# A change to a kernel

A Trainium2 kernel in raw Bass. Each change is traced through the code before it is run; then its result is given, and at the end why.

## The inputs

From the reference program:

~~~python
kernel_name = 'mk_conv_seq_d4_conv_nhwc384_r4_cfc780'
~~~

The reference program's inputs, by name, type and shape:

~~~text
x: float32 [16, 56, 56, 96]
L0_conv_mask_matrix: float32 [1024, 1, 49, 49]
L0_conv_norm1_scale: float32 [96]
L0_conv_norm1_bias: float32 [96]
L0_conv_qkv_w: float32 [96, 288]
L0_conv_qkv_b: float32 [288]
L0_conv_rel_bias_table: float32 [169, 12]
L0_conv_proj_w: float32 [96, 96]
L0_conv_proj_b: float32 [96]
L0_conv_norm2_scale: float32 [96]
L0_conv_norm2_bias: float32 [96]
L0_conv_mlp_w1: float32 [96, 384]
L0_conv_mlp_b1: float32 [384]
L0_conv_mlp_w2: float32 [384, 96]
L0_conv_mlp_b2: float32 [96]
L1_conv_norm1_w: float32 [96]
L1_conv_norm1_b: float32 [96]
L1_conv_qkv_w: float32 [96, 288]
L1_conv_qkv_b: float32 [288]
L1_conv_rel_bias_table: float32 [169, 12]
L1_conv_proj_w: float32 [96, 96]
L1_conv_proj_b: float32 [96]
L1_conv_norm2_w: float32 [96]
L1_conv_norm2_b: float32 [96]
L1_conv_mlp_w1: float32 [96, 384]
L1_conv_mlp_b1: float32 [384]
L1_conv_mlp_w2: float32 [384, 96]
L1_conv_mlp_b2: float32 [96]
L2_conv_norm1_w: float32 [96]
L2_conv_norm1_b: float32 [96]
L2_conv_qkv_w: float32 [288, 96]
L2_conv_qkv_b: float32 [288]
L2_conv_rel_bias_table: float32 [169, 12]
L2_conv_proj_w: float32 [96, 96]
L2_conv_proj_b: float32 [96]
L2_conv_norm2_w: float32 [96]
L2_conv_norm2_b: float32 [96]
L2_conv_fc1_w: float32 [384, 96]
L2_conv_fc1_b: float32 [384]
L2_conv_fc2_w: float32 [96, 384]
L2_conv_fc2_b: float32 [96]
L3_conv_ln1_g: float32 [96]
L3_conv_ln1_b: float32 [96]
L3_conv_qkv_w: float32 [96, 288]
L3_conv_qkv_b: float32 [288]
L3_conv_proj_w: float32 [96, 96]
L3_conv_proj_b: float32 [96]
L3_conv_rpb_table: float32 [169, 4]
L3_conv_ln2_g: float32 [96]
L3_conv_ln2_b: float32 [96]
L3_conv_fc1_w: float32 [96, 384]
L3_conv_fc1_b: float32 [384]
L3_conv_ln3_g: float32 [384]
L3_conv_ln3_b: float32 [384]
L3_conv_fc2_w: float32 [384, 96]
L3_conv_fc2_b: float32 [96]
~~~

## The kernel

This version passes the check below. Parts that the changes do not touch are left out, as marked.

~~~python
import numpy as np
import concourse.bass as bass
from concourse import mybir
from contextlib import ExitStack
F32 = mybir.dt.float32
ALU = mybir.AluOpType
ACT = mybir.ActivationFunctionType
AX = mybir.AxisListType
B, H, W, C = 16, 56, 56, 96
WS, SHIFT = 7, 3
N = WS * WS
NWR = H // WS
PAIRS_IMG = NWR * NWR // 2
ROW2 = 64
TOK = ROW2 + WS * WS
PAIR = 2 * N
IMGS = 4
GROUPS = B // IMGS
NP = IMGS * PAIRS_IMG
QUAD = 4
NQ = NP // QUAD
HID = 4 * C
HC = HID // 128
LAYERS = 4
EPS = 1e-5
HEADS = [12, 12, 12, 4]
KEYROW = 3 * N
TABLE = 2 * WS - 1
SQUARES = 4 * QUAD * PAIR
SHIFTS = (2 * 12 + 4) * N
ROOM = SQUARES + HC * QUAD * PAIR
KEYS_A, KEYS_B = 2 * N + 25, 2 * N + 24
WIDE_A, WIDE_B = 3 * QUAD * 9, 2 * QUAD * 9
FIRST = 3 * PAIRS_IMG
GRP = 32
P = 128
LAYER_COLS = 2 * P + C
# ... lines 38 to 53 left out
    def __init__(self, index, count, offset=0, pairs=0, pair_count=None):
        self.base, self.count, self.offset = index, count, offset
        self.pairs, self.pair_count = pairs, pair_count
        self.static = isinstance(index, int)
    def __add__(self, d):
        return Unit(self.base, self.count, self.offset + d, self.pairs, self.pair_count)
    def __sub__(self, d):
        return self + -d
    def pair(self, d):
        return Unit(self.pairs, self.pair_count, self.offset * QUAD + d)
    @property
    def index(self):
        return self.base + self.offset
    @property
    def done(self):
        return self.count + self.offset + 1
# ... lines 70 to 74 left out
    tokens = [*range(N), *range(ROW2, TOK), *range(N, ROW2)]
# ... lines 76 to 78 left out
    cuts = (slice(0, WS), slice(WS, 2 * WS - SHIFT), slice(2 * WS - SHIFT, None))
# ... lines 80 to 89 left out
VALUE_HEADS = {12: [5 * m + c for c in range(5) for m in range(3 if c < 2 else 2)], 4: [0, 2, 1, 3]}
def index_of_bias():
    at = np.stack(np.meshgrid(np.arange(WS), np.arange(WS), indexing="ij")).reshape(2, -1)
    rel = at[:, :, None] - at[:, None, :] + WS - 1
    return rel[0] * TABLE + rel[1]
def to_windows(x):
    x = np.roll(x, (-SHIFT, -SHIFT), axis=(1, 2)).reshape(GROUPS, IMGS, NWR, WS, 4, 2, WS, C)
    return x.transpose(0, 5, 3, 6, 1, 2, 4, 7).reshape(GROUPS, PAIR, NP * C)
def from_windows(y):
    y = y.reshape(GROUPS, 2, WS, WS, IMGS, NWR, 4, C).transpose(0, 4, 5, 2, 6, 1, 3, 7)
    return np.roll(y.reshape(B, H, W, C), (SHIFT, SHIFT), axis=(1, 2))
# ... lines 101 to 104 left out
    qkv, p, m1, m2, last, gains, bias = [], [], [], [], [], [], []
# ... lines 106 to 122 left out
        rows = np.zeros((P, HEADS[l] * N), np.float32)
# ... lines 124 to 133 left out
def build(nc, d, x_in, out, vs):
    ctx = ExitStack()
    with ctx:
        def sb(name, shape):
            return ctx.enter_context(nc.sbuf_tensor(name, shape, F32))
        def sem(name):
            return ctx.enter_context(nc.semaphore(name))
# ... lines 141 to 144 left out
        vpe = sb("vpe", [PAIR, NP])
        nmr = sb("nmr", [PAIR, NP])
# ... lines 147 to 149 left out
        bst = sb("bst", [PAIR, 4, QUAD, 6])
        agg = sb("agg", [PAIR, 4, QUAD, 2])
        isum = sb("isum", [PAIR, IMGS])
        imean = sb("imean", [PAIR, IMGS])
        ivar = sb("ivar", [PAIR, IMGS])
        irstd = sb("irstd", [PAIR, IMGS])
        ident = sb("ident", [P, P])
        turn = sb("turn", [TOK, TOK])
        kmask = sb("kmask", [P, 3])
        average = sb("average", [PAIR, PAIR])
        wqkv = sb("wqkv", [C + 1, LAYERS * LAYER_COLS])
        wp = sb("wp", [C + 1, LAYERS, C])
        w1 = sb("w1", [C + 1, LAYERS, HID])
        w2 = sb("w2", [P, LAYERS, HC, C])
        c2 = sb("c2", [P, LAYERS, C])
        gb = sb("gb", [C, LAYERS, 4])
        gb3 = sb("gb3", [P, 2, HC])
        w3 = sb("w3", [P, HC, C + 1])
        bias = [sb(f"bias{l}", [P, 1 if l == 0 else 4, HEADS[l] * N]) for l in range(LAYERS)]
        xn = sb("xn", [PAIR, QUAD, C])
        hT = sb("hT", [C + 1, QUAD, 2, N])
        QT = sb("QT", [P, 2, QUAD, PAIR])
        room = sb("room", [P, ROOM])
        S = sb("S", [TOK, QUAD, 12 * N])
        mx = sb("mx", [TOK, QUAD, 12])
        PT = sb("PT", [KEYS_A, 4, 5, PAIR])
# ... lines 176 to 181 left out
        OT = sb("OT", [C + 1, QUAD, PAIR])
        xn4 = sb("xn4", [PAIR, 2, QUAD, C])
        h4 = sb("h4", [C + 1, 2, QUAD, PAIR])
        G = sb("G", [P, 2, HC, QUAD * PAIR])
# ... lines 186 to 190 left out
        masked_bias = G[0:TOK, :, :, :].rearrange("p a b c -> p (a b c)")[:, 0:QUAD * 12 * N].rearrange(
            "p (s h n) -> p s h n", s=QUAD, h=12)
        Kbd = room[:, 0:2 * QUAD * 2 * KEYROW].rearrange("p (s j w a n) -> p s j w a n", s=2, j=QUAD, w=2, a=3)
        G2 = room[:, SQUARES:SQUARES + HC * QUAD * PAIR].rearrange("p (c q) -> p c q", c=HC)
        Gs = QT[:, :, :, :].rearrange("p s j q -> p s (j q)")
        shift3 = room[:, SHIFTS:SHIFTS + HC * P].rearrange("p (c q) -> p c q", c=HC)
        share3 = room[:, SHIFTS + HC * P:SHIFTS + (HC + 1) * P]
        Kfull = room[:, 0:2 * QUAD * PAIR].rearrange("p (s j n) -> p s j n", s=2, j=QUAD)
        mask4 = G[:, 0, 0, 0:4 * N].rearrange("p (a b) -> p a b", a=4)
        ps = ctx.enter_context(nc.psum_tensor("ps", [P, 8, 512], F32))
        s_const = sem("const_loaded")
        s_braw = sem("bias_raw_loaded")
        s_tab = sem("bias_tables_ready")
        s_memset = sem("pads_set")
        s_x = sem("x_loaded")
# ... lines 206 to 208 left out
        s_out = sem("x_stored")
# ... lines 210 to 223 left out
        (x_bn, x_agg, x_mv), (a_bn, a_agg, a_mv), (m_bn, m_agg, m_mv) = (
            [sem(f"{when}_{what}") for what in ("bn_stats_done", "bn_aggr_done", "mean_var_kept")]
            for when in ("load", "attention", "mlp"))
        s_chain = sem("norm_chain")
        s_nm = sem("norm_mean_ready")
        s_avg = sem("average_done")
        s_pow = sem("image_rstd_ready")
        s_nmr = sem("image_shift_ready")
# ... lines 232 to 235 left out
        m_xn, m_c2, m_t, m_h, m_w1, m_g, m_w2, m_res = (sem(n) for n in (
            "mlp_xn_ready", "mlp_bias_added", "mlp_xnT_done", "mlp_hT_ready", "mlp_w1_done",
            "mlp_gelu_ready", "mlp_w2_done", "mlp_residual_done"))
        l_sq, l_half, l_sum, l_mv, l_m2, l_var, l_vp, l_pow = (sem(n) for n in (
            "ln3_squares_ready", "ln3_two_parts_added", "ln3_squares_added", "ln3_moments_kept",
            "ln3_mean_squared", "ln3_var_ready", "ln3_var_eps", "ln3_rstd"))
        s_w3 = sem("ln3_weights_scaled")
        s_w3ps = sem("ln3_weight_sums_done")
        block = ctx.enter_context(nc.Block())
        def scores_of(nh, s):
            wide = KEYROW if nh == 12 else N
            return ps[0:TOK, 0:4, wide * (s % 2):wide * (s % 2 + 1)]
        PT_BANK = 4
        O_BANK, Z_BANK, X_BANK = 5, 6, 7
# ... lines 250 to 252 left out
        LAYER_WAITS = LAYERS * NP
        LAYER_QUADS = LAYERS * NQ
        RSTD_PHASES = 2 * LAYERS - 2
        def quad_steps(eng, base, body, full=4, first=0, last=NQ):
            skew, unroll = 2, 2
            pbase = base * QUAD if isinstance(base, int) else eng.snap(base * QUAD)
            for i in range(first - skew, first + full):
                body(Unit(0, base, i, 0, pbase), i, lambda d: first <= i + d < last)
            with eng.Fori(first + full, last - skew - unroll + 1, unroll) as r:
                n = eng.snap(base + r)
                r4 = eng.snap(r * QUAD)
                n4 = eng.snap(pbase + r4)
                nc.disable_value_cache = False
                for j in range(unroll):
                    body(Unit(r, n, j, r4, n4), j, lambda d: True)
                nc.disable_value_cache = True
            for i in range(last - skew, last + skew + 1):
                body(Unit(0, base, i, 0, pbase), i, lambda d: first <= i + d < last)
        def held_steps(eng, base):
            pbase = base * QUAD if isinstance(base, int) else eng.snap(base * QUAD)
            def step(body, i, **more):
                body(Unit(0, base, i, 0, pbase), i, lambda d: 0 <= i + d < NQ, **more)
            return step
        def rolled_steps(eng, base, body, last=NQ - 2):
            first, unroll = 4, 2
            pbase = eng.snap(base * QUAD)
            with eng.Fori(first, last - unroll + 1, unroll) as r:
                n = eng.snap(base + r)
                r4 = eng.snap(r * QUAD)
                n4 = eng.snap(pbase + r4)
                nc.disable_value_cache = False
                for j in range(unroll):
                    body(Unit(r, n, j, r4, n4), j, lambda d: True)
                nc.disable_value_cache = True
        def mlp_into_attention(of_mlp, mlp, of_att, attend):
            of_mlp(mlp, NQ - 2)
            of_att(attend, -2)
            of_mlp(mlp, NQ - 1)
            of_att(attend, -1, slots=(0, 1))
            of_mlp(mlp, NQ)
            of_att(attend, -1, slots=(2, 3))
            of_mlp(mlp, NQ + 1)
        def attention_into_mlp(of_att, attend, of_mlp, mlp):
            of_att(attend, NQ - 2)
            of_att(attend, NQ - 1)
            of_mlp(mlp, -2)
            of_att(attend, NQ, slots=(0, 1, 2))
            of_mlp(mlp, -1)
            of_att(attend, NQ, slots=(3,))
            of_mlp(mlp, 0)
            of_att(attend, NQ + 1)
            of_att(attend, NQ + 2)
            for i in range(1, 4):
                of_mlp(mlp, i)
        def fill(eng, layer):
            base, attend, _, enter, norm, _ = layer(0, 0)
            enter()
            norm()
            for i in (-2, -1):
                held_steps(eng, base)(attend, i)
        def all_layers(eng, layer, g):
            of_before = mlp_before = None
            for l in range(LAYERS):
                base, attend, mlp, enter, _, clear = layer(l, g)
                of = held_steps(eng, base)
                if l > 0:
                    enter()
                    clear()
                    mlp_into_attention(of_before, mlp_before, of, attend)
                else:
                    clear()
                for i in range(4):
                    of(attend, i)
                rolled_steps(eng, base, attend)
                attention_into_mlp(of, attend, of, mlp)
                rolled_steps(eng, base, mlp, NQ - 2 if l < LAYERS - 1 else NQ - 4)
                of_before, mlp_before = of, mlp
            for i in (NQ - 4, NQ - 3):
                of_before(mlp_before, i)
            base, attend, _, enter, _, _ = layer(0, eng.snap(g + 1))
            enter()
            mlp_into_attention(of_before, mlp_before, held_steps(eng, base), attend)
        def images_of(part):
            return (slice(0, IMGS - 1), slice(IMGS - 1, IMGS), slice(0, IMGS))[part]
        def norm_index(g, k, part):
            return g * 4 + 2 * k + part % 2
        def norm_bank(k, part):
            return X_BANK if k == 1 and part == 0 else O_BANK
        def early(l, i):
            return i.static and i.index < 0
        def turned_at(l, i):
            bank = (4 if i.index == -1 else 0) if early(l, i) else X_BANK
            return ps[0:C, bank, 0:QUAD * PAIR]
        def keys_at(l, i):
            return ps[0:P, 1 if early(l, i) else X_BANK, 0:QUAD * PAIR]
        def queries_at(l, i):
            return ps[0:P, 0 if early(l, i) else Z_BANK, 0:QUAD * PAIR]
        def qkv_at(l, j):
            return l * LAYER_COLS + j * P
        def blocks_of(nh, par, w):
            if nh == 4:
                v = Vl[:, par, w, :, :].rearrange("p a (m j n) -> p a m j n", m=2, j=QUAD)
                return [(PAIR, PAIR * m, 2 * m, v[:, :, m]) for m in range(2)]
            va = Va[:, par, w, :, :].rearrange("p a (m j n) -> p a m j n", m=3, j=QUAD)
            vb = Vb[:, par, w, :, :].rearrange("p a (m j n) -> p a m j n", m=2, j=QUAD)
            out = []
            for m in range(2):
                out.append((KEYS_A, 5 * N * m, 5 * m, va[:, :, m]))
                out.append((KEYS_B, 5 * N * m + KEYS_A, 5 * m + 2, vb[:, :, m]))
            out.append((PAIR, 10 * N, 10, va[0:PAIR, 0:2, 2]))
            return out
        def blocks_count(nh):
            return len(blocks_of(nh, 0, 0))
        def outputs_of(nh):
            n = C // nh + 1
            return ps[0:TOK, O_BANK, 0:QUAD * nh * n].rearrange("p (j h n) -> p j h n", j=QUAD, n=n)
        READS = {12: 6, 4: 2}
        GROUP_READS = 16 * sum(READS[nh] for nh in HEADS) * NQ // 2
        def spread_count(l, g, i, t):
            return g * GROUP_READS + 16 * sum(READS[nh] for nh in HEADS[0:l]) * NQ // 2 + (
                i.index - t + 2) * (8 * READS[HEADS[l]])
        def stand(eng):
            eng.sem_inc(s_stand, 1)
        def waits(eng):
            def wait(s, p):
                if not (p.static and p.index < 0):
                    eng.wait_ge(s, p.done)
            return wait
        def tokens(eng, g, store, s, first=0, last=IMGS, turn=0, turns=1):
            dram = out if store else x_in
            for image in range(first, last):
                if image % turns != turn:
                    continue
                at = slice(image * PAIRS_IMG, (image + 1) * PAIRS_IMG)
                far = dram[g, :, at.start * C:at.stop * C]
                near = x[:, (g % 2) * NP + at.start:(g % 2) * NP + at.stop, :].rearrange("p a c -> p (a c)")
                dst, src = (far, near) if store else (near, far)
                eng.dma_start(dst, src).then_inc(s, 16)
        def mask_quad(sp, g, q, slot):
            for w in range(2):
                at = (g * NP + q * QUAD) * N
                src = d["mask"][w, :, bass.ds(at, QUAD * N)]
                sp.dma_start(mask0[ROW2 * w:ROW2 * w + N, slot, :, :].rearrange("p a b -> p (a b)"), src).then_inc(s_mask[slot], 16)
        TOK_DMAS = IMGS
        HALF_DMAS = IMGS // 2
        n_const = [0]
        def load(eng, dst, src):
            eng.dma_start(dst, src).then_inc(s_const, 16)
            n_const[0] += 16
        STAGED = sum(HEADS[1:]) * N
        def stage(l):
            return room[:, sum(HEADS[1:l]) * N:sum(HEADS[1:l + 1]) * N]
        @block.sync
        def _(sp):
            nc.disable_value_cache = True
# ... lines 408 to 416 left out
            for g in range(GROUPS):
                for l in range(LAYERS):
# ... lines 419 to 435 left out
                            def part(dst, first, last, at, n):
                                src = bass.AP(vs.tensor, (par * PAIR + first) * (QUAD * 12 * 9) + at,
                                              [[QUAD * 12 * 9, last - first], [N * QUAD * 12 * 9, 2], [1, n]])
                                sp.dma_start(dst, src).then_inc(s_vb[par], 16)
# ... lines 440 to 462 left out
                    if l == 1 and g + 1 < GROUPS:
                        if g > 0:
                            sp.wait_ge(s_out, g * (16 * TOK_DMAS))
                        tokens(sp, g + 1, False, s_x)
                    if l == 2:
                        if g + 1 < GROUPS:
                            sp.wait_ge(s_x, (g + 1) * (16 * TOK_DMAS) + 16 * HALF_DMAS)
                        sp.sem_inc(s_next, 1)
            sp.wait_ge(m_res, GROUPS * LAYER_QUADS - NQ // 2)
            stand(sp)
            tokens(sp, GROUPS - 1, True, s_out, 0, IMGS // 2)
            sp.wait_ge(s_fin, GROUPS)
            tokens(sp, GROUPS - 1, True, s_out, IMGS // 2, IMGS, turn=0, turns=2)
            sp.wait_ge(s_out, (GROUPS - 1) * (16 * TOK_DMAS) + 2 * 16 * HALF_DMAS)
            stand(sp)
        @block.gpsimd
        def _(pool):
            pool.memset(eps[:], EPS)
            pool.memset(negone[:], -1.0)
            pool.memset(neghalf[:], -0.5).then_inc(s_memset, 1)
            pool.wait_ge(s_memset, 2)
            def layer(l, g):
                xb = 0 if isinstance(g, int) else pool.snap((g % 2) * NP, min_val=0, max_val=NP)
                base = 0 if isinstance(g, int) else pool.snap(g * LAYER_QUADS + l * NQ)
                def image_rstd(group, k, part):
                    of = images_of(part)
                    pool.wait_ge(s_nm, norm_index(group, k, part) + 1)
                    pool.tensor_tensor(irstd[:, of], ivar[:, of], neghalf[:, of], ALU.pow).then_inc(s_pow, 1)
                def norm():
                    image_rstd(0, 0, 2)
                    pool.wait_ge(s_pow, 1)
                    pool.sem_inc(s_pow, 1)
                def mean_count(first):
                    count = g * NQ + first.index // QUAD + 1
                    return count if first.static else pool.snap(count)
                def token_rstd(first, phase):
                    count = (g * RSTD_PHASES + phase) * NQ
                    count = count + first.index // QUAD if first.static else pool.snap(count + first.index // QUAD)
                    four = bass.ds(first.index, QUAD)
                    pool.tensor_tensor(rstd[:, four], mv[:, four, 1], eps[:, :], ALU.add).then_inc(s_ve, 1)
                    pool.wait_ge(s_ve, count + 1)
                    stand(pool)
                    pool.tensor_tensor(rstd[:, four], rstd[:, four], neghalf[:, :], ALU.pow).then_inc(s_rstd, 1)
                    if l == LAYERS - 1:
                        minus = mean_count(first)
                        pool.tensor_tensor(nmr[:, four], mv[:, four, 0], negone[:, :], ALU.mult).then_inc(l_neg, 1)
                        pool.wait_ge(s_rstd, count + 1)
                        pool.wait_ge(l_neg, minus)
                        stand(pool)
                        pool.tensor_tensor(nmr[:, four], nmr[:, four], rstd[:, four], ALU.mult).then_inc(l_nmr, 1)
                wait = waits(pool)
                n = HEADS[l] * N
                def masked(quad, j, s):
                    if s == 0:
                        loaded = (g * NQ + quad.index - j % 2 + 2) * 16
                        pool.wait_ge(s_mask[j % 2], loaded if quad.static else pool.snap(loaded))
                    masks_of = mask0[:, j % 2, s, :].unsqueeze(1).to_broadcast([TOK, 12, N])
                    pool.tensor_tensor(masked_bias[:, s, :, :],
                                       bias[0][0:TOK, 0, :].rearrange("p (h k) -> p h k", k=N), masks_of,
                                       ALU.add).then_inc(a_mb, 1)
                def attend(i, j, on, slots=range(QUAD)):
                    def below(p):
                        wait(a_mx, i.pair(p))
                        v = S[:, p, 0:n].rearrange("p (h k) -> p h k", k=N)
                        m = mx[:, p, 0:HEADS[l]].unsqueeze(2).to_broadcast([TOK, HEADS[l], N])
                        pool.tensor_tensor(v, v, m, ALU.subtract).then_inc(a_sub, 1)
                    for s in slots:
                        if s == 0 and on(0):
                            below(0)
                            if l == 0:
                                wait(a_bi, i.pair(-1))
                                masked(i, j, 3)
                            below(1)
                        if s == 1 and l > 0 and on(2):
                            ahead = i + 2
                            four = bass.ds(ahead.index * QUAD, QUAD)
                            known = (g * RSTD_PHASES + 2 * l - 2) * NQ + ahead.index + 1
                            pool.wait_ge(s_rstd, known if i.static else pool.snap(known))
                            if on(1):
                                wait(a_t1, i + 1)
                            pool.tensor_tensor(xn[:, :, :], x[:, bass.ds(xb + ahead.index * QUAD, QUAD), :],
                                               mv[:, four, 0:1].to_broadcast([PAIR, QUAD, C]),
                                               ALU.subtract).then_inc(a_xc, 1)
                            wait(a_xc, i + 2)
                            pool.tensor_tensor(xn[:, :, :], xn[:, :, :],
                                               rstd[:, bass.ds((i + 2).index * QUAD, QUAD)].unsqueeze(2)
                                               .to_broadcast([PAIR, QUAD, C]), ALU.mult).then_inc(a_xn, 1)
                        if l == 0 and s == 2 and on(1):
                            if early(l, i) and not isinstance(g, int):
                                pool.wait_ge(m_w2, base - 1)
                            wait(a_bi, i.pair(1))
                            masked(i + 1, j + 1, 0)
                            masked(i + 1, j + 1, 1)
                        if s == 3 and on(0):
                            below(2)
                            below(3)
                        if l == 0 and s == 3 and on(1):
                            if early(l, i) and not isinstance(g, int):
                                pool.wait_ge(m_w2, base)
                            wait(a_bi, i.pair(2))
                            masked(i + 1, j + 1, 2)
                        if l == 0 and s == 3 and i.static and i.index == NQ - 1:
                            image_rstd(g, 1, 0)
                        if s == 2 and on(-3):
                            done = i - 3
                            wait(a_agg, done)
                            stand(pool)
                            pool.tensor_copy(mv[:, bass.ds(done.index * QUAD, QUAD), :],
                                             agg[:, (j + 1) % 2, :, :]).then_inc(a_mv, 1)
                            if l > 0:
                                wait(a_mv, done)
                                token_rstd(Unit(done.index * QUAD, None), 2 * l - 1)
                def enter():
                    if l == 0:
                        pool.sem_inc(a_xc, NQ)
                mwait = waits(pool)
                def mlp(i, j0, on):
# ... lines 580 to 584 left out
                    if on(1):
# ... lines 586 to 588 left out
                        b = c2[0:PAIR, l, :].unsqueeze(1).to_broadcast([PAIR, QUAD, C])
                        pool.tensor_tensor(v, v, b, ALU.add).then_inc(m_c2, 1)
                    if l < LAYERS - 1 and on(-2):
                        mwait(m_mv, i - 2)
                        token_rstd(Unit((i - 2).index * QUAD, None), 2 * l)
                    if l == LAYERS - 1 and on(0):
                        pool.wait_ge(l_sq, g * NQ + i.index + 1)
                        mwait(m_w2, i - 2)
                        pool.tensor_tensor(Gs[:, s, :], G2[:, 0, :], G2[:, 1, :], ALU.add).then_inc(l_half, 1)
                        pool.wait_ge(l_half, g * NQ + i.index + 1)
                        pool.tensor_tensor(Gs[:, s, :], Gs[:, s, :], G2[:, 2, :], ALU.add).then_inc(l_sum, 1)
                    if l == LAYERS - 1 and on(-1):
                        o = (s + 1) % 2
                        pool.wait_ge(l_vp, g * NQ + i.index)
                        mwait(m_res, i - 3)
                        pool.tensor_tensor(r3[:, o, :], vp3[:, o, :], neghalf[:, 0:QUAD],
                                           ALU.pow).then_inc(l_pow, 1)
# ... lines 606 to 612 left out
        def _(act):
# ... lines 614 to 617 left out
            load(act, turn[:, :], d["turn"])
            load(act, wqkv[:, :], d["wqkv"])
            load(act, gb[:, :, :].rearrange("p l j -> p (l j)"), d["gb"])
            load(act, wp[:, :, :].rearrange("p l n -> p (l n)"), d["wp"])
            load(act, w2[:, :, :, :].rearrange("p l c n -> p (l c n)"), d["w2"])
            load(act, bias[0][:, 0, :], d["bias0"])
            load(act, mask4[:, :, :].rearrange("p a b -> p (a b)"), d["mask4"])
            act.dma_start(room[:, 0:STAGED], d["bias"]).then_inc(s_braw, 16)
            act.wait_ge(s_const, n_const[0])
            act.wait_ge(s_memset, 2)
            def layer(l, g):
                xb = 0 if isinstance(g, int) else act.snap((g % 2) * NP, min_val=0, max_val=NP)
                base = 0 if isinstance(g, int) else act.snap(g * LAYER_QUADS + l * NQ)
# ... lines 631 to 633 left out
                def attend(i, j, on, slots=range(QUAD)):
                    o = (j + 1) % 2
                    def key_slot(a):
                        return act.activation(
                            Kbd[:, o, :, :, a, :].rearrange("p j w n -> p (j w) n"),
                            keys_at(l, i).rearrange("p (g n) -> p g n", n=N), ACT.Copy, scale=kmask[:, a:a + 1])
                    def rise(quad, p):
                        wait(a_sub, quad.pair(p))
                        act.activation(S[:, p, 0:nh * N], S[:, p, 0:nh * N], ACT.Exp).then_inc(a_exp, 1)
                    def turned(quad, p):
                        rows = KEYS_A if nh == 12 else PAIR
                        wait(a_pt, quad.pair(p))
                        act.activation(PT[0:rows, p, 0:blocks, :].rearrange("p b q -> p (b q)"),
                                       ps[0:rows, PT_BANK, 0:blocks * PAIR], ACT.Copy).then_inc(a_pte, 1)
                    for s in slots:
                        if l == 0 and s == 0 and on(2):
                            ahead = i + 2
                            act.wait_ge(s_nmr, g * 2 + (1 if i.static and i.index < 4 else 2))
                            if not i.static:
                                stand(act)
# ... lines 654 to 656 left out
                            act.activation(xn[:, :, :], x[:, bass.ds(xb + ahead.index * QUAD, QUAD), :],
                                           ACT.Identity, bias=nmr[:, at], scale=vpe[:, at]).then_inc(a_xn, 1)
                        if s == 0 and on(-1):
                            rise(i - 1, 2)
# ... lines 661 to 697 left out
                def mlp(i, j0, on):
                    s = j0 % 2
                    if on(1):
# ... lines 701 to 703 left out
                        act.activation(h4[0:C, t, :, :].rearrange("p a b -> p (a b)"),
                                       ps[0:C, t, 0:QUAD * PAIR], ACT.Identity,
                                       bias=gb[:, l, 3:4], scale=gb[:, l, 2:3]).then_inc(m_h, 1)
                    if l == LAYERS - 1 and i.static and i.index == -2:
                        act.wait_ge(l_nmr, lbase + NQ // 2)
# ... lines 709 to 721 left out
                    if on(0):
                        mwait(m_w1, i)
                        mwait(m_w2, i - 2)
                        func = ACT.Gelu_apprx_tanh if l == 0 else ACT.Gelu
                        act.activation(G[:, s, :, :], ps[:, 2:2 + HC, 0:QUAD * PAIR], func).then_inc(m_g, 1)
                        if l == LAYERS - 1:
                            mwait(m_g, i)
                            if not (i.static and i.index < 1):
                                act.wait_ge(l_sum, lbase + i.index)
                            act.activation(G2, G[:, s, :, :], ACT.Square).then_inc(l_sq, 1)
                return base, attend, mlp, lambda: None, lambda: None, lambda: None
            fill(act, layer)
            with act.Fori(0, GROUPS) as g:
                all_layers(act, layer, g)
            act.wait_ge(s_fin, GROUPS)
            tokens(act, GROUPS - 1, True, s_out, IMGS // 2, IMGS, turn=1, turns=2)
        @block.tensor
        def _(pe):
            pe.wait_ge(s_const, n_const[0])
            pe.wait_ge(s_memset, 2)
            pe.wait_ge(s_w3, 1)
            for c in range(HC):
                pe.matmul(ps[:, 0, 0:C], share3, w3[:, c, 0:C], start=(c == 0), stop=(c == HC - 1))
            for c in range(HC):
                last = pe.matmul(ps[:, 1, 0:C], shift3[:, c, :], w2[:, LAYERS - 1, c, :],
                                 start=(c == 0), stop=(c == HC - 1))
            last.then_inc(s_w3ps, 1)
            pe.wait_ge(s_w3, 2)
            def layer(l, g):
                base = 0 if isinstance(g, int) else pe.snap(g * LAYER_QUADS + l * NQ)
                wait = waits(pe)
                nh = HEADS[l]
                blocks = blocks_count(nh)
                Ops = outputs_of(nh)
                def busy(bank, times, wide=512):
                    for _ in range(times):
                        pe.matmul(ps[:, bank, 512 - wide:512], ident[:, :], w2[:, :, :, :].rearrange("p l c n -> p (l c n)")[:, 0:wide], start=True, stop=True)
                def average_of(group, k, part, n):
                    of = images_of(part)
                    pe.wait_ge(s_avg, norm_index(group, k, part) * 4 + 2 * n + 1)
                    pe.matmul(ps[0:PAIR, norm_bank(k, part), of], average[:, :], isum[:, of],
                              start=True, stop=True).then_inc(s_avg, 1)
                def norm():
                    for n in range(2):
                        busy(2, 4)
                        average_of(0, 0, 2, n)
                def attend(i, j, on, slots=range(QUAD)):
                    t, o = j % 2, (j + 1) % 2
                    def project(dst, which):
                        at = slice(qkv_at(l, which), qkv_at(l, which + 1))
                        return pe.matmul(dst[0:at.stop - at.start, :], wqkv[:, at],
                                         hT[:, :, :, :].rearrange("p j w n -> p (j w n)"), start=True, stop=True)
                    def weigh(par, pairs):
                        pieces = [blocks_of(nh, par, w) for w in range(2)]
                        for p in pairs:
                            for b in range(blocks):
                                for w in range(2):
                                    rows, _, h, v = pieces[w][b]
                                    v = v[:, :, p]
                                    out = Ops[ROW2 * w:ROW2 * w + N, p, h:h + v.shape[1], :]
                                    last = pe.matmul(out, PT[0:rows, p, b, N * w:N * (w + 1)], v,
                                                     start=(nh == 4 or b % 2 == 0), stop=True, skip_group_check=True)
                        return last
# ... lines 785 to 798 left out
                    def turn_pair(quad, p):
                        wait(a_pte, quad.pair(p - 1))
                        if i.static and i.index == 0 and p > 0:
                            busy(4, 1)
                        if i.static and on(-1) and not on(1):
                            busy(4, 1, 256)
                        wait(a_exp, quad.pair(p))
                        for b, (rows, at, _, _) in enumerate(blocks_of(nh, 0, 0)):
                            last = pe.transpose(ps[0:rows, PT_BANK, PAIR * b:PAIR * b + TOK],
                                                S[:, p, at:at + rows], turn[:, :])
                        last.then_inc(a_pt, 1)
# ... lines 810 to 909 left out
                def first(p, t, bank):
                    mwait(m_xn, p)
                    for j in range(QUAD):
                        last = pe.transpose(ps[0:C, bank, PAIR * j:PAIR * (j + 1)], xn4[:, t, j, :], ident[0:PAIR, 0:PAIR])
                    last.then_inc(m_t, 1)
# ... lines 915 to 942 left out
        def _(dve):
            def stats(u, half, at, n, t, bn):
                stand(dve)
                for j in range(n):
                    last = dve.bn_stats(bst[:, t, j, :], x[:, half + (at + j), :])
                last.then_inc(bn, 1)
            def aggregate(u, n, t, bn, ag):
                dve.wait_ge(bn, u.done)
                stand(dve)
                for j in range(n):
                    last = dve.bn_aggr(agg[:, t, j, :], bst[:, t, j, :])
                last.then_inc(ag, 1)
            def keep(u, at, n, t, ag, kept):
                dve.wait_ge(ag, u.done)
                dve.tensor_copy(mv[:, bass.ds(at, n), :], agg[:, t, 0:n, :]).then_inc(kept, 1)
            def all_stats(u, half, at, n, t, bn, ag, kept):
                stats(u, half, at, n, t, bn)
                aggregate(u, n, t, bn, ag)
                keep(u, at, n, t, ag, kept)
            def load_stats(i, j, on):
                if on(0):
                    stats(i, 0, i.index * QUAD, QUAD, j % 2, x_bn)
                if on(-1):
                    aggregate(i - 1, QUAD, (j + 1) % 2, x_bn, x_agg)
                    keep(i - 1, (i - 1).index * QUAD, QUAD, (j + 1) % 2, x_agg, x_mv)
            dve.memset(mask0[:], 0.0).then_inc(s_maskpad, 1)
            for t in (hT, OT, h4):
                dve.memset(t[:], 1.0)
            for t in (Va, Vb, Vl):
                last = dve.memset(t[:], 0.0)
            last.then_inc(s_memset, 1)
            dve.wait_ge(s_x0, 16 * HALF_DMAS)
            quad_steps(dve, 0, load_stats, 2, 0, NQ // 2)
            dve.wait_ge(s_x, 16 * HALF_DMAS)
            quad_steps(dve, 0, load_stats, 2, NQ // 2, NQ)
            dve.wait_ge(s_const, n_const[0])
            dve.memset(share3, 1.0 / HID)
            dve.memset(w3[:, :, C], 1.0 / HID)
            for c in range(HC):
                dve.tensor_copy(shift3[:, c, :], gb3[:, 1, c:c + 1].to_broadcast([P, P]))
            for c in range(HC):
                last = dve.tensor_scalar(w3[:, c, 0:C], w2[:, LAYERS - 1, c, :], gb3[:, 0, c:c + 1], None, ALU.mult)
            last.then_inc(s_w3, 1)
            dve.wait_ge(s_w3ps, 1)
            dve.tensor_tensor(w3[:, :, 0:C], w3[:, :, 0:C], ps[:, 0, 0:C].unsqueeze(1).to_broadcast([P, HC, C]),
                              ALU.subtract)
            dve.tensor_tensor(c2[:, LAYERS - 1, :], c2[:, LAYERS - 1, :], ps[:, 1, 0:C], ALU.add).then_inc(s_w3, 1)
            dve.wait_ge(s_braw, 16)
            for l in range(1, LAYERS):
                nh = HEADS[l]
                for v in range(4):
                    last = dve.tensor_tensor(bias[l][:, v, :].rearrange("p (h k) -> p h k", k=N),
                                             stage(l).rearrange("p (h k) -> p h k", k=N),
                                             mask4[:, v, :].unsqueeze(1).to_broadcast([P, nh, N]), ALU.add)
            last.then_inc(s_tab, 1)
            dve.wait_ge(s_tab, 1)
            def layer(l, g):
                known_group = isinstance(g, int)
                xb = 0 if known_group else dve.snap((g % 2) * NP, min_val=0, max_val=NP)
                next_xb = 0 if known_group else dve.snap(((g + 1) % 2) * NP, min_val=0, max_val=NP)
                base = 0 if known_group else dve.snap(g * LAYER_QUADS + l * NQ)
                wait = waits(dve)
# ... lines 1005 to 1009 left out
                def image_views(part):
                    of = images_of(part)
                    means = mv[:, :, 0].rearrange("p (i a) -> p i a", i=IMGS)[:, of, :]
                    dev = vpe[:, :].rearrange("p (i a) -> p i a", i=IMGS)[:, of, :]
                    pairs = slice(of.start * PAIRS_IMG, of.stop * PAIRS_IMG)
                    imb = imean[:, of].unsqueeze(2).to_broadcast([PAIR, of.stop - of.start, PAIRS_IMG])
                    return of, means, dev, pairs, imb
                def image_sums(group, k, part):
                    of, means, _, _, _ = image_views(part)
                    done = FIRST // QUAD if part == 0 else NQ
                    if k:
                        dve.wait_ge(a_mv, base + done)
                    else:
                        dve.wait_ge(x_mv, group * NQ + done)
                    stand(dve)
                    dve.reduce_sum(isum[:, of], means, axis=AX.X).then_inc(s_avg, 1)
                def image_squares(group, k, part):
                    of, means, dev, pairs, imb = image_views(part)
                    at, ch = norm_index(group, k, part) * 4, norm_index(group, k, part) * 6
                    dve.wait_ge(s_avg, at + 2)
                    stand(dve)
                    dve.tensor_copy(imean[:, of], ps[0:PAIR, norm_bank(k, part), of]).then_inc(s_chain, 1)
                    dve.wait_ge(s_chain, ch + 1)
                    stand(dve)
                    dve.tensor_tensor(dev, means, imb, ALU.subtract).then_inc(s_chain, 1)
                    dve.wait_ge(s_chain, ch + 2)
                    stand(dve)
                    dve.tensor_tensor(vpe[:, pairs], vpe[:, pairs], vpe[:, pairs], ALU.mult).then_inc(s_chain, 1)
                    dve.wait_ge(s_chain, ch + 3)
                    stand(dve)
                    dve.tensor_tensor(vpe[:, pairs], vpe[:, pairs], mv[:, pairs, 1], ALU.add).then_inc(s_chain, 1)
                    dve.wait_ge(s_chain, ch + 4)
                    stand(dve)
                    dve.reduce_sum(isum[:, of], dev, axis=AX.X).then_inc(s_avg, 1)
                def image_var(group, k, part):
                    of, means, _, _, imb = image_views(part)
                    dve.wait_ge(s_avg, norm_index(group, k, part) * 4 + 4)
                    stand(dve)
                    dve.tensor_scalar(ivar[:, of], ps[0:PAIR, norm_bank(k, part), of], EPS, None,
                                      ALU.add).then_inc(s_nm, 1)
                    dve.tensor_copy(means, imb).then_inc(s_chain, 1)
                def image_scale(group, k, part):
                    of, _, dev, pairs, _ = image_views(part)
                    dve.wait_ge(s_pow, norm_index(group, k, part) + 1)
                    stand(dve)
                    dve.tensor_copy(dev, irstd[:, of].unsqueeze(2).to_broadcast(
                        [PAIR, of.stop - of.start, PAIRS_IMG])).then_inc(s_chain, 1)
                    dve.wait_ge(s_chain, norm_index(group, k, part) * 6 + 6)
                    stand(dve)
                    if k == 0:
                        dve.scalar_tensor_tensor(nmr[:, pairs], mv[:, pairs, 0], -1.0, vpe[:, pairs], ALU.mult,
                                                 ALU.mult).then_inc(s_nmr, 1)
                    stand(dve)
                def norm():
                    image_sums(0, 0, 2)
                    image_squares(0, 0, 2)
                    image_var(0, 0, 2)
                    image_scale(0, 0, 2)
                    dve.wait_ge(s_nmr, 1)
                    for s, n in ((s_avg, 4), (s_chain, 6), (s_nm, 1), (s_nmr, 1)):
                        dve.sem_inc(s, n)
                scale = vpe if l == 0 else rstd
                def normed(dst, p):
                    return dve.tensor_scalar(dst, x[:, xb + p, :], mv[:, p, 0:1], scale[:, bass.ds(p, 1)],
                                             ALU.subtract, ALU.mult)
                Ops = outputs_of(nh)
                def enter():
                    if l not in (0, 3):
                        return
                    dve.memset(Vd[:, 0:QUAD * (C + nh)].rearrange("p (m n) -> p m n", n=dh + 1)[:, :, dh],
                               1.0).then_inc(s_vones, 1)
                def clear():
                    dve.memset(ps[:, O_BANK, :], 1.0).then_inc(s_ones, 1)
                    dve.wait_ge(s_ones, g * LAYERS + l + 1)
                    stand(dve)
                def attend(i, j, on, slots=range(QUAD)):
# ... lines 1086 to 1091 left out
                    def bias_and_max(s):
                        u = i.pair(s)
                        if l == 0:
                            b = masked_bias[:, s, :, :].rearrange("p h k -> p (h k)")
                            dve.wait_ge(a_mb, g * NP + u.index + 1)
                            if not i.static:
                                stand(dve)
# ... lines 1099 to 1245 left out
_CONST = constants()
def kernel(**inputs):
# ... lines 1248 to 1251 left out
    def give(name, a):
        a = np.ascontiguousarray(a)
        arrays[name + "_dram"] = a
        d[name] = nc.dram_tensor(name + "_dram", a.shape, mybir.dt.from_np(a.dtype), kind="ExternalInput").ap()
# ... lines 1256 to 1260 left out
    out = nc.dram_tensor("out_0_dram", (GROUPS, PAIR, NP * C), F32, kind="ExternalOutput").ap()
    vs = nc.dram_tensor("v_between", (2, PAIR, QUAD * 12 * 9), F32, kind="Internal").ap()
# ... lines 1263 to 1266 left out
~~~

## The check

Each version is built for the chip and then run in the instruction-level simulator with its race detector on. The run must end, and the outputs must be finite and agree with the reference within bounds. A version can fail by a data race, a semaphore race, a deadlock, NaN or inf, wrong values, a read of memory that it has not written, or a refusal by the build. The simulator fills memory that was never written with NaN and refuses most reads of bytes that still belong to an earlier tile.

## Change 1, to the kernel above

~~~diff
--- before.py
+++ after.py
@@ -153,6 +153,7 @@
         imean = sb("imean", [PAIR, IMGS])
         ivar = sb("ivar", [PAIR, IMGS])
         irstd = sb("irstd", [PAIR, IMGS])
+        ifirst = sb("ifirst", [PAIR, IMGS, 2])
         ident = sb("ident", [P, P])
         turn = sb("turn", [TOK, TOK])
         kmask = sb("kmask", [P, 3])
@@ -194,6 +195,8 @@
         G2 = room[:, SQUARES:SQUARES + HC * QUAD * PAIR].rearrange("p (c q) -> p c q", c=HC)
         Gs = QT[:, :, :, :].rearrange("p s j q -> p s (j q)")
         shift3 = room[:, SHIFTS:SHIFTS + HC * P].rearrange("p (c q) -> p c q", c=HC)
+        bfirst = room[0:PAIR, SHIFTS + (HC + 1) * P:SHIFTS + (HC + 1) * P + 6 * NP].rearrange(
+            "p (i a s) -> p i a s", i=IMGS, s=6)
         share3 = room[:, SHIFTS + HC * P:SHIFTS + (HC + 1) * P]
         Kfull = room[:, 0:2 * QUAD * PAIR].rearrange("p (s j n) -> p s j n", s=2, j=QUAD)
         mask4 = G[:, 0, 0, 0:4 * N].rearrange("p (a b) -> p a b", a=4)
@@ -240,6 +243,8 @@
             "ln3_squares_ready", "ln3_two_parts_added", "ln3_squares_added", "ln3_moments_kept",
             "ln3_mean_squared", "ln3_var_ready", "ln3_var_eps", "ln3_rstd"))
         s_w3 = sem("ln3_weights_scaled")
+        s_first = sem("first_image_stats")
+        s_gather = sem("first_image_gathered")
         s_w3ps = sem("ln3_weight_sums_done")
         block = ctx.enter_context(nc.Block())
         def scores_of(nh, s):
@@ -388,6 +393,10 @@
                 near = x[:, (g % 2) * NP + at.start:(g % 2) * NP + at.stop, :].rearrange("p a c -> p (a c)")
                 dst, src = (far, near) if store else (near, far)
                 eng.dma_start(dst, src).then_inc(s, 16)
+        def last_pairs(eng, a, b):
+            eng.dma_start(out[GROUPS - 1, :, a * C:b * C],
+                          x[:, (GROUPS - 1) % 2 * NP + a:(GROUPS - 1) % 2 * NP + b, :].rearrange("p a c -> p (a c)")
+                          ).then_inc(s_out, 16)
         def mask_quad(sp, g, q, slot):
             for w in range(2):
                 at = (g * NP + q * QUAD) * N
@@ -397,8 +406,11 @@
         HALF_DMAS = IMGS // 2
         n_const = [0]
         def load(eng, dst, src):
-            eng.dma_start(dst, src).then_inc(s_const, 16)
-            n_const[0] += 16
+            rows = dst.shape[0]
+            cuts = (0, rows - 1, rows) if rows in (C + 1, TOK) else (0, rows)
+            for a, b in zip(cuts, cuts[1:]):
+                eng.dma_start(dst[a:b, :], src[a:b, :]).then_inc(s_const, 16)
+                n_const[0] += 16
         STAGED = sum(HEADS[1:]) * N
         def stage(l):
             return room[:, sum(HEADS[1:l]) * N:sum(HEADS[1:l + 1]) * N]
@@ -471,9 +483,15 @@
             sp.wait_ge(m_res, GROUPS * LAYER_QUADS - NQ // 2)
             stand(sp)
             tokens(sp, GROUPS - 1, True, s_out, 0, IMGS // 2)
+            sp.wait_ge(m_res, GROUPS * LAYER_QUADS - NQ // 4)
+            stand(sp)
+            tokens(sp, GROUPS - 1, True, s_out, IMGS // 2, IMGS - 1)
+            sp.wait_ge(m_res, GROUPS * LAYER_QUADS - NQ // 8)
+            stand(sp)
+            last_pairs(sp, NP - 2 * 4 * QUAD, NP - 4 * QUAD)
             sp.wait_ge(s_fin, GROUPS)
-            tokens(sp, GROUPS - 1, True, s_out, IMGS // 2, IMGS, turn=0, turns=2)
-            sp.wait_ge(s_out, (GROUPS - 1) * (16 * TOK_DMAS) + 2 * 16 * HALF_DMAS)
+            last_pairs(sp, NP - 4 * QUAD, NP - 2 * QUAD)
+            sp.wait_ge(s_out, (GROUPS - 1) * (16 * TOK_DMAS) + 16 * (IMGS - 1 + 3))
             stand(sp)
         @block.gpsimd
         def _(pool):
@@ -481,6 +499,16 @@
             pool.memset(negone[:], -1.0)
             pool.memset(neghalf[:], -0.5).then_inc(s_memset, 1)
             pool.wait_ge(s_memset, 2)
+            pool.wait_ge(s_const, n_const[0])
+            pool.wait_ge(s_braw, 16)
+            for l in range(1, LAYERS):
+                nh = HEADS[l]
+                for v in range(4):
+                    last = pool.tensor_tensor(bias[l][:, v, :].rearrange("p (h k) -> p h k", k=N),
+                                              stage(l).rearrange("p (h k) -> p h k", k=N),
+                                              mask4[:, v, :].unsqueeze(1).to_broadcast([P, nh, N]), ALU.add)
+            last.then_inc(s_tab, 1)
+            pool.wait_ge(s_tab, 1)
             def layer(l, g):
                 xb = 0 if isinstance(g, int) else pool.snap((g % 2) * NP, min_val=0, max_val=NP)
                 base = 0 if isinstance(g, int) else pool.snap(g * LAYER_QUADS + l * NQ)
@@ -734,7 +762,7 @@
             with act.Fori(0, GROUPS) as g:
                 all_layers(act, layer, g)
             act.wait_ge(s_fin, GROUPS)
-            tokens(act, GROUPS - 1, True, s_out, IMGS // 2, IMGS, turn=1, turns=2)
+            last_pairs(act, NP - 2 * QUAD, NP)
         @block.tensor
         def _(pe):
             pe.wait_ge(s_const, n_const[0])
@@ -746,7 +774,6 @@
                 last = pe.matmul(ps[:, 1, 0:C], shift3[:, c, :], w2[:, LAYERS - 1, c, :],
                                  start=(c == 0), stop=(c == HC - 1))
             last.then_inc(s_w3ps, 1)
-            pe.wait_ge(s_w3, 2)
             def layer(l, g):
                 base = 0 if isinstance(g, int) else pe.snap(g * LAYER_QUADS + l * NQ)
                 wait = waits(pe)
@@ -763,8 +790,9 @@
                               start=True, stop=True).then_inc(s_avg, 1)
                 def norm():
                     for n in range(2):
-                        busy(2, 4)
+                        busy(2, 4 if n == 0 else 2)
                         average_of(0, 0, 2, n)
+                    pe.wait_ge(s_w3, 2)
                 def attend(i, j, on, slots=range(QUAD)):
                     t, o = j % 2, (j + 1) % 2
                     def project(dst, which):
@@ -959,12 +987,6 @@
                 stats(u, half, at, n, t, bn)
                 aggregate(u, n, t, bn, ag)
                 keep(u, at, n, t, ag, kept)
-            def load_stats(i, j, on):
-                if on(0):
-                    stats(i, 0, i.index * QUAD, QUAD, j % 2, x_bn)
-                if on(-1):
-                    aggregate(i - 1, QUAD, (j + 1) % 2, x_bn, x_agg)
-                    keep(i - 1, (i - 1).index * QUAD, QUAD, (j + 1) % 2, x_agg, x_mv)
             dve.memset(mask0[:], 0.0).then_inc(s_maskpad, 1)
             for t in (hT, OT, h4):
                 dve.memset(t[:], 1.0)
@@ -972,9 +994,17 @@
                 last = dve.memset(t[:], 0.0)
             last.then_inc(s_memset, 1)
             dve.wait_ge(s_x0, 16 * HALF_DMAS)
-            quad_steps(dve, 0, load_stats, 2, 0, NQ // 2)
-            dve.wait_ge(s_x, 16 * HALF_DMAS)
-            quad_steps(dve, 0, load_stats, 2, NQ // 2, NQ)
+            for image in range(IMGS):
+                if image == IMGS // 2:
+                    dve.wait_ge(s_x, 16 * HALF_DMAS)
+                for a in range(PAIRS_IMG):
+                    last = dve.bn_stats(bfirst[:, image, a, :], x[:, image * PAIRS_IMG + a, :])
+                last.then_inc(s_first, 1)
+                dve.wait_ge(s_first, image + 1)
+                dve.bn_aggr(ifirst[:, image, :], bfirst[:, image, :, :].rearrange("p a s -> p (a s)")).then_inc(s_gather, 1)
+            dve.wait_ge(s_gather, IMGS)
+            for s in (x_bn, x_agg, x_mv):
+                dve.sem_inc(s, NQ)
             dve.wait_ge(s_const, n_const[0])
             dve.memset(share3, 1.0 / HID)
             dve.memset(w3[:, :, C], 1.0 / HID)
@@ -983,19 +1013,6 @@
             for c in range(HC):
                 last = dve.tensor_scalar(w3[:, c, 0:C], w2[:, LAYERS - 1, c, :], gb3[:, 0, c:c + 1], None, ALU.mult)
             last.then_inc(s_w3, 1)
-            dve.wait_ge(s_w3ps, 1)
-            dve.tensor_tensor(w3[:, :, 0:C], w3[:, :, 0:C], ps[:, 0, 0:C].unsqueeze(1).to_broadcast([P, HC, C]),
-                              ALU.subtract)
-            dve.tensor_tensor(c2[:, LAYERS - 1, :], c2[:, LAYERS - 1, :], ps[:, 1, 0:C], ALU.add).then_inc(s_w3, 1)
-            dve.wait_ge(s_braw, 16)
-            for l in range(1, LAYERS):
-                nh = HEADS[l]
-                for v in range(4):
-                    last = dve.tensor_tensor(bias[l][:, v, :].rearrange("p (h k) -> p h k", k=N),
-                                             stage(l).rearrange("p (h k) -> p h k", k=N),
-                                             mask4[:, v, :].unsqueeze(1).to_broadcast([P, nh, N]), ALU.add)
-            last.then_inc(s_tab, 1)
-            dve.wait_ge(s_tab, 1)
             def layer(l, g):
                 known_group = isinstance(g, int)
                 xb = 0 if known_group else dve.snap((g % 2) * NP, min_val=0, max_val=NP)
@@ -1061,10 +1078,34 @@
                                                  ALU.mult).then_inc(s_nmr, 1)
                     stand(dve)
                 def norm():
-                    image_sums(0, 0, 2)
-                    image_squares(0, 0, 2)
-                    image_var(0, 0, 2)
-                    image_scale(0, 0, 2)
+                    mean, var = ifirst[:, :, 0], ifirst[:, :, 1]
+                    every = [PAIR, IMGS, PAIRS_IMG]
+                    scales, shifts = (t[:, :].rearrange("p (i a) -> p i a", i=IMGS) for t in (vpe, nmr))
+                    dve.tensor_scalar(isum[:, :], mean, float(PAIRS_IMG), None, ALU.mult).then_inc(s_avg, 1)
+                    dve.wait_ge(s_avg, 2)
+                    dve.tensor_copy(imean[:, :], ps[0:PAIR, O_BANK, 0:IMGS]).then_inc(s_chain, 1)
+                    dve.wait_ge(s_chain, 1)
+                    dve.tensor_tensor(mean, mean, imean[:, :], ALU.subtract).then_inc(s_chain, 1)
+                    dve.wait_ge(s_chain, 2)
+                    dve.tensor_tensor(mean, mean, mean, ALU.mult).then_inc(s_chain, 1)
+                    dve.wait_ge(s_chain, 3)
+                    dve.tensor_tensor(mean, mean, var, ALU.add).then_inc(s_chain, 1)
+                    dve.wait_ge(s_chain, 4)
+                    dve.tensor_scalar(isum[:, :], mean, float(PAIRS_IMG), None, ALU.mult).then_inc(s_avg, 1)
+                    dve.wait_ge(s_avg, 4)
+                    dve.tensor_scalar(ivar[:, :], ps[0:PAIR, O_BANK, 0:IMGS], EPS, None, ALU.add).then_inc(s_nm, 1)
+                    dve.wait_ge(s_w3ps, 1)
+                    dve.tensor_tensor(w3[:, :, 0:C], w3[:, :, 0:C],
+                                      ps[:, 0, 0:C].unsqueeze(1).to_broadcast([P, HC, C]), ALU.subtract)
+                    dve.tensor_tensor(c2[:, LAYERS - 1, :], c2[:, LAYERS - 1, :], ps[:, 1, 0:C],
+                                      ALU.add).then_inc(s_w3, 1)
+                    dve.wait_ge(s_pow, 1)
+                    dve.tensor_copy(scales, irstd[:, :].unsqueeze(2).to_broadcast(every)).then_inc(s_chain, 1)
+                    dve.scalar_tensor_tensor(mean, imean[:, :], -1.0, irstd[:, :], ALU.mult,
+                                             ALU.mult).then_inc(s_chain, 1)
+                    dve.wait_ge(s_chain, 6)
+                    dve.tensor_copy(shifts, mean.unsqueeze(2).to_broadcast(every)).then_inc(s_nmr, 1)
+                    dve.wait_ge(s_tab, 1)
                     dve.wait_ge(s_nmr, 1)
                     for s, n in ((s_avg, 4), (s_chain, 6), (s_nm, 1), (s_nmr, 1)):
                         dve.sem_inc(s, n)
~~~

### Trace

1. The diff in order.
 - `ifirst` [98, 4, 2]: new SBUF tensor.
 - `bfirst`: a view into `room`.
 - `s_first`, `s_gather`: new semaphores.
 - `last_pairs`: stores part of the last image, counted on `s_out`.
 - `load`: splits tensors of 97 or 113 rows in two, and counts both on `s_const`.
 - sync tail: waits on `m_res`, then stores in smaller pieces.
 - gpsimd: builds the bias tables from `stage(l)` and `mask4`, after new waits on `s_const` and `s_braw`.
 - scalar tail: `last_pairs`.
 - tensor: `wait_ge(s_w3, 2)` moves to the end of `norm`; one `busy` count shrinks.
 - vector: statistics per image into `bfirst` and `ifirst`; table work removed; `w3`/`c2` correction moved; `norm` rewritten.

2. Does `bfirst` fit in `room`, clear of the other setup data? NP = 4*32 = 128, HC = 3, SHIFTS = 28*49 = 1372. `shift3` is columns 1372..1756, `share3` is 1756..1884, and `bfirst` is 1884..1884+768 = 2652. ROOM = 1568+1176 = 2744. The staged biases end at STAGED = 28*49 = 1372. The view fits and is disjoint from all three.

3. Could scalar's `Kbd` (columns 0..2352) overwrite `bfirst`, `shift3` or the staged biases too early? Scalar's first layer-0 normalisation waits `s_nmr` >= 1, and keys follow from it. `s_nmr` comes from `dve.tensor_copy(shifts, ...)`, after `dve.wait_ge(s_pow, 1)`. `s_pow` comes from gpsimd's `image_rstd`, which follows `pool.wait_ge(s_tab, 1)` in that stream. So the staged biases are consumed first. `shift3` reads end at `s_w3ps`, which vector waits for before `s_nmr`. `bfirst` reads end at `s_gather` >= 4. That suspicion closes, although vector's own `s_tab` wait comes after the `s_nmr` increment.

4. Are the first-image statistics right? Per image, 32 calls write `bfirst[:, image, a, :]`, 6 values each. `s_first` reaches image+1 and `bn_aggr` reads 192 values. Every element of `bfirst` and `ifirst` is written before it is read, under those names; the last read in `norm` follows `s_gather` >= 4. `x` images 0 and 1 are guarded by `s_x0`, images 2 and 3 by `s_x` >= 32. Each partition's mean and variance now cover 32 pairs of 96 channels.

5. Is the variance formula kept? `isum` = 32*mean is averaged on tensor into bank 5, giving `imean`. Then (mean - imean)^2 + var, times 32, is averaged again. Variance over all pairs already contains the spread between pairs, so the total is the old quantity.

6. Do the counts in `norm` agree? `s_avg`: vector 1, tensor 2, vector 3, tensor 4; the waits are 1, 2, 3, 4. `s_chain`: four steps, then `scales` 5 and the shift product 6, matching `wait_ge(s_chain, 6)`. `s_nm` and `s_pow` go to 1. The trailing `sem_inc` values 4, 6, 1, 1 are the old ones. `x_bn`, `x_agg` and `x_mv` each get NQ = 32, as the 32 quads gave.

7. Can the moved `s_w3` wait hang, or let PSUM be overwritten? Tensor does the two setup products after `s_w3` >= 1, which vector raises before `norm`. In `norm` tensor touches banks 2 and 5 only, while vector later reads banks 0 and 1. Tensor leaves `norm` only at `s_w3` >= 2, raised after those reads. No cycle, no bank shared.

8. Does the final store cover everything? `m_res` total minus 8 means 24 quads = 96 pairs: images 0 to 2. Minus 4 means 112 pairs, and the piece 96..112 goes out. After `s_fin`, 112..120 and 120..128 follow. The DMAs are 2+1+1+1+1 = 6, and the wait is 3*64 + 16*(3+3). Both agree.

9. Does splitting `load` break a count? Rows 97 give cuts (0, 96, 97), rows 113 give (0, 112, 113), and `n_const[0] += 16` sits inside the loop, so a total taken after all loads is right. Which waits take it after all loads? Scalar, tensor and vector do: their bodies follow scalar's `load(act, mask4...)`.

10. Gpsimd's new line is `pool.wait_ge(s_const, n_const[0])`. Its body stands after sync and before scalar. `n_const[0]` is a Python number read when that line is traced, so it holds only what sync has loaded: call it 16K. Sync's loads are partly left out (lines 408 to 416). Scalar's printed loads (`turn`, `wqkv`, `gb`, `wp`, `w2`, `bias0`, `mask4`) add to the count only later.

11. What can meet that wait? Scalar's DMAs also increment `s_const`, on another queue and with no order against sync's. The value 16K can be made by any mix of sync's and scalar's completions. The Trainium skill's DMA page states that an intermediate count on a semaphore shared by DMAs in flight does not tell which bytes landed. So this wait is met by different increments on different schedules. The older code keeps separate semaphores such as `s_x0`, `s_x` and `s_mask[slot]`, and waits for totals.

12. Does `pool.wait_ge(s_braw, 16)` cover the gap? `s_braw` covers `room[:, 0:STAGED]`. It is issued by scalar after `mask4`, but the same page says completion is not first-in first-out per issuing engine. So the gpsimd read of `mask4[:, v, :]` may not be ordered behind its load, a possible data race as well. The removed vector code ran after `dve.wait_ge(s_const, n_const[0])` with the full total.

13. Are the new gpsimd operands legal? All are in SBUF with 128 partitions and float32; none is in PSUM. Later `masked_bias` writes over `mask4` inside `G` follow `s_tab` in the same stream.

14. Ranking: the arithmetic, counts and stores hold. The short `s_const` wait is present on every schedule and is reached at the wait itself, before the `mask4` read that follows it. Were sync to load no constants, the wait would be for zero and at most the possible data race would remain. The forecast is a semaphore race on `s_const`, with the data race on `mask4` as the near alternative.

Verdict before the run: it fails with a semaphore race (chance of passing: 8 in 100).

### Result

The version failed with a semaphore race.

~~~text
SemaphoreRace: Pool (I-2203) waits for semaphore $100 const_loaded >= 80, which can be met by SP (I-54) (incremented it to 16), Activation (I-6806) (incremented it to 32), SP (I-55) (incremented it to 48), Activation (I-6807) (incremented it to 64), SP (I-56) (incremented it to 80) and also by Activation (I-6813) (incremented it to 208), Activation (I-6814) (incremented it to 224), Activation (I-6815) (incremented it to 240), Activation (I-6816) (incremented it to 256), Activation (I-6817) (incremented it to 272): on hardware the wait may pass after either.
~~~

## Trying a fix

Steps 10 to 12 found it: `const_loaded >= 80` is 16 for each of sync's five counted DMAs, but Activation's I-6806 and I-6807 reach it too. Gpsimd needs only `mask4` and the staged biases; counting both on `s_braw`, total 32, keeps the tables independent of vector's work.

~~~diff
--- before.py
+++ after.py
@@ -500,6 +500,5 @@
             pool.memset(neghalf[:], -0.5).then_inc(s_memset, 1)
             pool.wait_ge(s_memset, 2)
-            pool.wait_ge(s_const, n_const[0])
-            pool.wait_ge(s_braw, 16)
+            pool.wait_ge(s_braw, 32)
             for l in range(1, LAYERS):
                 nh = HEADS[l]
@@ -650,5 +649,5 @@
             load(act, w2[:, :, :, :].rearrange("p l c n -> p (l c n)"), d["w2"])
             load(act, bias[0][:, 0, :], d["bias0"])
-            load(act, mask4[:, :, :].rearrange("p a b -> p (a b)"), d["mask4"])
+            act.dma_start(mask4[:, :, :].rearrange("p a b -> p (a b)"), d["mask4"]).then_inc(s_braw, 16)
             act.dma_start(room[:, 0:STAGED], d["bias"]).then_inc(s_braw, 16)
             act.wait_ge(s_const, n_const[0])
~~~

Two printed DMAs raise `s_braw`, so 32 is its full total and gpsimd starts after both operands have landed. The other `n_const[0]` waits shrink by 16 with the load that left them. `bias[0]` stays ordered through vector's full wait and `s_nm`. The main risk is a fault hidden behind the first: the new `norm` no longer writes `mv` for group 0, and a left-out line may read it. Passing is likely. Chance of passing: 80 in 100.

The patched version passed the check.

The run confirms that the race on `s_const` is gone and that the check finds no other fault behind it, the forecast's `mv` risk included; the patched version was not run on a chip. The tables are not wholly independent of vector's work, as the try had it: gpsimd still waits for `s_memset` at 2, which counts vector's memsets. The patch cures the fault and keeps the tables on gpsimd. The scalar, tensor and vector waits on `s_const` no longer cover `mask4`, whose printed setup reads are gpsimd's alone. That 32 is the full total assumes no left-out line raises `s_braw`; the pass agrees.

## Why change 1 failed

The deciding rule is in the Trainium skill's DMA page: while DMAs that share a semaphore are in flight, an intermediate count does not show which bytes landed. By that page a count of 80 proves nothing about `mask4` on a chip either. Before change 1, vector built the tables after the total known once scalar's loads had been traced.

The trace in hindsight. The forecast was right, by the real cause. Steps 10 and 11 decided it, and they hold. Recounted: the `bfirst` end 2652 within ROOM 2744, the six final store DMAs, and the counts in `norm` hold. Step 10 left sync's load count open because those lines are left out; the message settles it as 80 / 16 = 5 DMAs, so the zero case in step 14 does not arise. The possible second fault of step 12, an unordered `mask4` read, is not in the message; in the patched version `s_braw` at 32 covers both DMAs.

To carry over. When a wait uses a Python counter that several engines' bodies add to, and the wait is added or moved, check which loads have been traced by then: a partial total on a semaphore shared by DMAs that are in flight together proves nothing about which data landed.
